# A change to a kernel

A Trainium2 kernel in Tile. Each change is traced through the code before it is run; then its result is given, and at the end why.

## The inputs

From the reference program:

~~~python
kernel_name = 'mk_xattn_ffn_d2_seqx_r2_a0cdf3'
~~~

The reference program's inputs, by name, type and shape:

~~~text
x: float32 [2, 2048, 512]
ctx_1024: float32 [2, 128, 512]
mask_BxS2_bf0: bool [2, 128]
mask_1x1xSxS2_bk0: bool [1, 1, 2048, 128]
L0_xattn_Wq: float32 [512, 1024]
L0_xattn_Wk: float32 [512, 1024]
L0_xattn_Wv: float32 [512, 1024]
L0_xattn_Wo: float32 [1024, 512]
L0_xattn_ln_g: float32 [512]
L0_xattn_ln_b: float32 [512]
L0_ffn_clip_x: float32 [1]
L0_ffn_clip_down: float32 [1]
L0_ffn_w_gate: float32 [1408, 512]
L0_ffn_w_up: float32 [1408, 512]
L0_ffn_w_down: float32 [512, 1408]
L1_xattn_Wq: float32 [512, 512]
L1_xattn_bq: float32 [512]
L1_xattn_Wk: float32 [512, 512]
L1_xattn_bk: float32 [512]
L1_xattn_Wv: float32 [512, 512]
L1_xattn_bv: float32 [512]
L1_xattn_Wo: float32 [512, 512]
L1_xattn_bo: float32 [512]
L1_ffn_Wg: float32 [512, 512]
L1_ffn_bg: float32 [512]
L1_ffn_We: float32 [8, 512, 512]
L1_ffn_be: float32 [8, 512]
~~~

## The kernel

This version passes the check below. Parts that the changes do not touch are left out, as marked.

~~~python
import math
from contextlib import ExitStack
import numpy as np
import concourse.bass as bass
import concourse.tile as tile
from concourse import bass_isa, mybir
from concourse._compat import with_exitstack
from concourse.masks import make_identity
F32 = mybir.dt.float32
BF16 = mybir.dt.bfloat16
I32 = mybir.dt.int32
U32 = mybir.dt.uint32
U8 = mybir.dt.uint8
I8 = mybir.dt.int8
AF = mybir.ActivationFunctionType
ALU = mybir.AluOpType
AX = mybir.AxisListType
PSUM = bass.MemoryType.PSUM
DRAM = bass.MemoryType.DRAM
P = 128
B, S, T, D = 2, 2048, 128, 512
ND = D // P
NT = B * S // P
TPB = S // P
H0, DH0 = 16, 64
E0 = H0 * DH0
NG = H0 // 4
GROK = 30.0
H1, DH1 = 16, 32
I = 1408
NI = I // P
NE = 8
EPS = 1e-5
DX = D + 4
NTA = 22
NJA = NTA - (NE - 1)
NJB = NT - NJA + NE - 1
RAISE = 4.0
NOWHERE = float(2**20)
QMAX = 127.0
MAGIC = 12582912.0
MASKED = 1e-9
B0 = 256
NB0 = B0 // P
BF = 512
NBF = BF // P
B1 = 256
NB1 = B1 // P
@with_exitstack
def two_layers(ctx: ExitStack, tc: tile.TileContext, a, out):
# ... lines 51 to 53 left out
    const = ctx.enter_context(tc.tile_pool(name="const", bufs=1))
    xres = ctx.enter_context(tc.tile_pool(name="xres", bufs=1))
    small = ctx.enter_context(tc.tile_pool(name="small", bufs=4))
    dram = ctx.enter_context(tc.tile_pool(name="dram", bufs=1, space=DRAM))
    def load(dst, src):
        nc.sync.dma_start(out=dst, in_=src)
    ident = const.tile([P, P], F32, name="ident")
    make_identity(nc, ident)
    minus_half = const.tile([P, 1], F32, name="minus_half")
    nc.vector.memset(minus_half, -0.5)
    raised = const.tile([P, 1], F32, name="raised")
    nc.vector.memset(raised, 0.0)
    nc.vector.memset(raised[:1, :], RAISE)
    xw = [xres.tile([P, DX], F32, name=f"x{n}") for n in range(NT)]
    xs = [x[:, :D] for x in xw]
    def variance(x):
        st = small.tile([P, nc.vector.BN_STATS_DIM], F32, name="st")
        nc.vector.bn_stats(out=st, in_=x)
        mv = small.tile([P, nc.vector.BN_AGGR_DIM], F32, name="mv")
        nc.vector.bn_aggr(out=mv, in_=st)
        return mv
    def rsqrt_eps(dst, var):
        ve = small.tile([P, 1], F32, name="ve")
        nc.vector.tensor_scalar(ve, var, EPS, None, ALU.add)
        nc.gpsimd.tensor_tensor(dst, ve, minus_half, ALU.pow)
    def center(dst, x, mean, scale):
        nc.vector.tensor_scalar(dst, x, mean, scale, ALU.subtract, ALU.mult)
    def norm(dst, x):
        mv = variance(x)
        r = small.tile([P, 1], F32, name="r")
        rsqrt_eps(r, mv[:, 1:2])
        center(dst, x, mv[:, 0:1], r)
    def transposed(psum, src, n=ND):
        pt = psum.tile([P, n, P], F32, name="pt", tag="m")
        for c in range(n):
            nc.tensor.transpose(pt[:, c, :], src[:, c * P : (c + 1) * P], ident)
        return pt
    ffd = ExitStack()
    ffdp = ffd.enter_context(tc.tile_pool(name="ffd", bufs=1, side="right"))
    wdT = ffdp.tile([P, NI, D], BF16, name="wdT")
    sd = ffdp.tile([P, ND], F32, name="sd")
    sdb = ffdp.tile([P, D], F32, name="sdb")
    hmax = ffdp.tile([P, NT // NBF * NI], F32, name="hmax")
    ffu = ExitStack()
    ffup = ffu.enter_context(tc.tile_pool(name="ffu", bufs=1, side="right"))
    wgT = ffup.tile([P, ND, I], BF16, name="wgT")
    wuT = ffup.tile([P, ND, I], BF16, name="wuT")
    sg = ffup.tile([P, NI], F32, name="sg")
    su = ffup.tile([P, NI], F32, name="su")
    identb = ffup.tile([P, P], BF16, name="identb")
    nc.vector.tensor_copy(identb, ident)
    ones = ffup.tile([P, P], F32, name="ones")
    nc.vector.memset(ones, 1.0)
    mean1 = ffup.tile([P, NT], F32, name="mean1")
    rstd1 = ffup.tile([P, NT], F32, name="rstd1")
    amax1 = ffup.tile([P, NT], F32, name="amax1")
    wqs = [pool.tile([P, 2, 2, D], F32, name=f"wq{i}") for i, pool in enumerate((ffdp, ffup))]
# ... lines 111 to 115 left out
    with ExitStack() as l0:
        w0 = l0.enter_context(tc.tile_pool(name="w0", bufs=1))
        psm = l0.enter_context(tc.tile_pool(name="psm", bufs=2, space=PSUM))
        psq = l0.enter_context(tc.tile_pool(name="psq", bufs=1, space=PSUM))
        pss = l0.enter_context(tc.tile_pool(name="pss", bufs=1, space=PSUM))
        kTe = w0.tile([P, NG, B * T], F32, name="kTe")
        kTo = w0.tile([P, NG, B * T], F32, name="kTo")
        vh = [w0.tile([P, H0, DH0], F32, name=f"vh{b}") for b in range(B)]
        lng = w0.tile([P, ND], F32, name="lng")
        lnb = w0.tile([P, ND], F32, name="lnb")
        pad = w0.tile([P, B], F32, name="pad")
        wo = w0.tile([P, E0 // P, D], F32, name="wo")
        wtmp = l0.enter_context(tc.tile_pool(name="wtmp", bufs=2))
        mid = l0.enter_context(tc.tile_pool(name="mid", bufs=2))
        order = [b * TPB + j * NB0 + t for j in range(TPB // NB0) for b in range(B) for t in range(NB0)]
        homes = order[-23:]
        cx = [xs[n] for n in homes[16:18]]
        kvT = [xs[n].rearrange("p (c t) -> p c t", c=2) for n in homes[18:20]]
        turns_k = [xs[n].rearrange("p (i b t) -> p i b t", i=2, b=B) for n in homes[20:22]]
        cosk, sink = (xs[homes[22]][:, i * T : (i + 1) * T] for i in range(2))
        padu = w0.tile([P, B], U8, name="padu")
        for b in range(B):
# ... lines 138 to 144 left out
        for name in ("L0_ffn_clip_x", "L0_ffn_clip_down"):
            clips[name] = w0.tile([P, 1], F32, name=f"clip_{name}")
            nc.scalar.dma_start(out=clips[name], in_=a[name].partition_broadcast(P))
        wk, wv = [], []
        for g in range(NG):
            wk.append([])
            for i in range(2):
                w = xs[homes[2 * g + i]]
                load(w, a["L0_xattn_Wk"][g, :, i * D : (i + 1) * D])
                wk[g].append(w.rearrange("p (c o f) -> p c o f", c=2, o=2))
        for n in order[:NB0]:
            load(xs[n], x_in[n])
        xnTs = {}
        def features_in(k):
            xnTs[k] = mid.tile([P, ND, B0], F32, name="xnT", bufs=3)
            load(xnTs[k], a["x_turned"][k // B, k % B])
        for c in range(ND):
            wv.append([])
            for f in range(E0 // D):
                w = xs[homes[8 + 2 * c + f]]
                load(w, a["L0_xattn_Wv"][c * P : (c + 1) * P, f * D : (f + 1) * D])
                wv[c].append(w)
        for i, w in enumerate(wqs):
            load(w, a["L0_xattn_Wq"][2 * i * P : 2 * (i + 1) * P].rearrange("(c p) o f -> p c o f", p=P))
        for n in order[NB0 : 2 * NB0]:
            load(xs[n], x_in[n])
        tabs = {}
        def tables_in(j):
            tabs[j] = []
            for name in ("rope_cos", "rope_sin"):
                tab = mid.tile([P, B0], F32, name=name)
                load(tab, a[name][:, j * B0 : (j + 1) * B0])
                tabs[j].append(tab)
        tables_in(0)
        load(wo, a["L0_xattn_Wo"].rearrange("(c p) f -> p c f", p=P))
        for n in order[2 * NB0 : -23]:
            load(xs[n], x_in[n])
        def context():
            mvs, rs = [], []
            for b in range(B):
                mvs.append(variance(cx[b]))
                rs.append(small.tile([P, 1], F32, name="r"))
# ... lines 187 to 189 left out
            for b in range(B):
                pt = transposed(psm, cx[b])
                for c in range(ND):
                    dst = kvT[c // 2][:, c % 2, b * T : (b + 1) * T]
                    if b == 0:
                        nc.scalar.activation(
                            dst, pt[:, c, :], AF.Identity, bias=lnb[:, c : c + 1], scale=lng[:, c : c + 1]
                        )
                    else:
                        nc.vector.tensor_scalar(
                            dst, pt[:, c, :], lng[:, c : c + 1], lnb[:, c : c + 1], ALU.mult, ALU.add
                        )
        def keys(g):
            pk = psm.tile([P, 2, B * T], F32, name="pk", tag="m")
# ... lines 204 to 209 left out
            for k, (par, tab) in enumerate(((0, cosk), (1, sink), (1, cosk), (0, sink))):
# ... lines 211 to 214 left out
                )
            nc.gpsimd.tensor_tensor(kTe[:, g, :].rearrange("p (b k) -> p b k", b=B), t[0], t[1], ALU.subtract)
            nc.gpsimd.tensor_tensor(kTo[:, g, :].rearrange("p (b k) -> p b k", b=B), t[2], t[3], ALU.add)
        def values(b, f):
            pv = psq.tile([P, D], F32, name="pv", tag="pw", bufs=NB0)
            for c in range(ND):
                nc.tensor.matmul(
                    pv, kvT[c // 2][:, c % 2, b * T : (b + 1) * T], wv[c][f], start=(c == 0), stop=(c == ND - 1)
                )
            h = D // DH0
            nc.scalar.copy(vh[b][:, f * h : (f + 1) * h, :], pv.rearrange("p (h e) -> p h e", e=DH0))
        def quantised(w, scale):
            cols = w.shape[1]
            am = small.tile([P, 1], F32, name="am")
            nc.vector.tensor_reduce(am, w, AX.X, ALU.max, apply_absolute_value=True)
            nc.vector.tensor_scalar(scale, am, 1.0 / QMAX, None, ALU.mult)
            inv = small.tile([P, 1], F32, name="inv")
            nc.vector.reciprocal(inv, scale)
            nc.vector.tensor_scalar(w, w, inv, MAGIC, ALU.mult, ALU.add)
            wb = wtmp.tile([P, cols], BF16, name=f"wb_{cols}", bufs=2 if cols == D else 1)
            nc.vector.tensor_scalar(wb, w, MAGIC, None, ALU.subtract)
            return wb
        def gate_up_in(name, i):
            w = wtmp.tile([P, D], F32, name="w_in", tag="w_in", bufs=1)
            load(w, a[name][i * P : (i + 1) * P, :])
            return w
        def gate_up(w, dst, scales, i):
            wb = quantised(w, scales[:, i : i + 1])
            def turn():
                nc.sync.dma_start(out=dst[:, :, i * P : (i + 1) * P], in_=wb, transpose=True)
            return turn
        def down_in(j):
            w = wtmp.tile([P, I], F32, name="w_down", tag="w_down", bufs=1)
            load(w, a["L0_ffn_w_down"][j * P : (j + 1) * P, :])
            return w
        def down(w, j):
            wb = quantised(w, sd[:, j : j + 1])
            def turn():
                nc.sync.dma_start(out=wdT[:, :, j * P : (j + 1) * P], in_=wb, transpose=True)
            return turn
        makes = [(gate_up_in, ("L0_ffn_w_gate", i), gate_up, (wgT, sg, i)) for i in range(NI)]
        makes += [(gate_up_in, ("L0_ffn_w_up", i), gate_up, (wuT, su, i)) for i in range(NI)]
# ... lines 257 to 261 left out
        stat_dram = dram.tile([len(blocks), NB0, 2, P], F32, name="stat_dram")
        sc = pss.tile([P, 4, 512], F32, name="sc")
        def normed(k):
            stats[k] = small.tile([P, NB0, 2], F32, name="stat")
            for t, n in enumerate(tiles[k]):
                mv = variance(xs[n])
                ve = small.tile([P, 1], F32, name="ve")
                nc.vector.tensor_scalar(ve, mv[:, 1:2], 1.0 + EPS, EPS * EPS, ALU.mult, ALU.add)
                nc.vector.tensor_copy(stats[k][:, t, 0:1], mv[:, 0:1])
                nc.gpsimd.tensor_tensor(stats[k][:, t, 1:2], ve, minus_half, ALU.pow)
            if k > 1:
                features_in(k)
                turned_in(k)
        def turned_in(k):
            nc.sync.dma_start(out=stat_dram[k].rearrange("t s p -> p (t s)"), in_=stats[k].rearrange("p t s -> p (t s)"))
            along[k] = mid.tile([P, NB0, 2, P], F32, name="along", bufs=1)
            load(along[k], stat_dram[k].partition_broadcast(P))
        def by_token(k, i, op, engine):
            x = xnTs[k].rearrange("p c (t q) -> p c t q", t=NB0)
            engine.tensor_tensor(x, x, along[k][:, :, i].unsqueeze(1).to_broadcast([P, ND, NB0, P]), op)
        def centered(k):
            by_token(k, 0, ALU.subtract, nc.gpsimd)
        def scaled(k):
            by_token(k, 1, ALU.mult, nc.vector)
        def first_blocks(k):
            xn = mid.tile([P, NB0, D], F32, name="xn", tag="xnT", bufs=3)
            for t, n in enumerate(tiles[k]):
                center(xn[:, t, :], xs[n], stats[k][:, t, 0:1], stats[k][:, t, 1:2])
            xnTs[k] = mid.tile([P, ND, B0], F32, name="xnT", bufs=3)
            def rest():
                for c0 in range(0, ND, 2):
                    pt = psm.tile([P, 2, B0], F32, name="pt", tag="m")
                    for c in range(2):
                        for t in range(NB0):
                            nc.tensor.transpose(
                                pt[:, c, t * P : (t + 1) * P], xn[:, t, (c0 + c) * P : (c0 + c + 1) * P], ident
                            )
                    affine(k, c0, pt)
            return rest
        def affine(k, c0, pt=None):
            for c in range(c0, c0 + 2):
                nc.scalar.activation(
                    xnTs[k][:, c, :], xnTs[k][:, c, :] if pt is None else pt[:, c - c0, :], AF.Identity, bias=lnb[:, c : c + 1], scale=lng[:, c : c + 1]
                )
        def queries(u, par):
            k, g = divmod(u, NG)
            j, b = blocks[k]
            if par == 0:
                if j not in tabs:
                    tables_in(j)
                ropes[u] = [mid.tile([P, B0], F32, name=f"rt{i}", bufs=1) for i in range(4)]
            pq, rt = psm.tile([P, B0], F32, name="pq", tag="m"), ropes[u]
            for c in range(ND):
                nc.tensor.matmul(
                    pq, wqs[c // 2][:, c % 2, par, g * P : (g + 1) * P], xnTs[k][:, c, :], start=(c == 0), stop=(c == ND - 1)
                )
            cos, sin = tabs[j]
            if par == 0:
                nc.vector.tensor_tensor(rt[0], pq, cos, ALU.mult)
                nc.vector.tensor_tensor(rt[1], pq, sin, ALU.mult)
                return
            qs[u] = [mid.tile([P, B0], F32, name=f"q{i}") for i in range(2)]
            nc.vector.tensor_tensor(rt[2], pq, sin, ALU.mult)
            nc.gpsimd.tensor_tensor(qs[u][0], rt[0], rt[2], ALU.subtract)
            nc.vector.tensor_tensor(rt[3], pq, cos, ALU.mult)
            nc.gpsimd.tensor_tensor(qs[u][1], rt[3], rt[1], ALU.add)
        def scores(u):
            k, g = divmod(u, NG)
# ... lines 330 to 337 left out
            prs[u] = pr = mid.tile([P, 4, B0], F32, name="pr")
            nc.scalar.activation(pr, sc[:, :, :B0], AF.Tanh, scale=1.0 / (math.sqrt(DH0) * GROK))
            nc.scalar.activation(pr, pr, AF.Exp, bias=pad[:, b : b + 1], scale=GROK)
            if j == 0:
                nc.gpsimd.affine_select(
# ... lines 343 to 345 left out
        def mixed(u):
            k, g = divmod(u, NG)
            b = blocks[k][1]
            atts[u] = mid.tile([P, 2, B0], F32, name="att")
            for at, lhs in enumerate((None, 0, 32)):
                for h in range(4):
                    nc.tensor.matmul(
                        sc[32 * h : 32 * h + 32, at, B0:],
                        ones[:, :32] if lhs is None else vh[b][:, 4 * g + h, lhs : lhs + 32],
                        prs[u][:, h, :], start=True, stop=True, tile_position=(0, 32 * h),
                    )
            rd = mid.tile([P, B0], F32, name="rd", bufs=1)
            nc.vector.reciprocal(rd, sc[:, 0, B0:])
            nc.vector.tensor_tensor(atts[u], sc[:, 1:3, B0:], rd.unsqueeze(1).to_broadcast([P, 2, B0]), ALU.mult)
        def projected(u, t):
            k, g = divmod(u, NG)
            if g == 0:
                pws[k, t] = psq.tile([P, D], F32, name="pw", tag="pw", bufs=NB0)
            pw = pws[k, t]
            for f in range(2):
                nc.tensor.matmul(
                    pw, atts[u][:, f, t * P : (t + 1) * P], wo[:, 2 * g + f, :],
                    start=(g == 0 and f == 0), stop=(g == NG - 1 and f == 1),
                )
        def finished(k, t):
            n = tiles[k][t]
            nc.vector.tensor_tensor(xs[n], xs[n], pws[k, t], ALU.add)
            mv = variance(xs[n])
            nc.vector.tensor_copy(mean1[:, n : n + 1], mv[:, 0:1])
            rsqrt_eps(rstd1[:, n : n + 1], mv[:, 1:2])
        def largest(k, t):
            n = tiles[k][t]
            xn = mid.tile([P, D], F32, name="xn1", bufs=1)
            center(xn, xs[n], mean1[:, n : n + 1], rstd1[:, n : n + 1])
            nc.vector.tensor_reduce(amax1[:, n : n + 1], xn, AX.X, ALU.max, apply_absolute_value=True)
        def steps_along(j):
            dg = wtmp.tile([P, P], F32, name="dg", bufs=1)
            nc.vector.tensor_scalar(dg, ident, sd[:, j : j + 1], None, ALU.mult)
            def rest():
                pd = psm.tile([P, P], F32, name="pdg", tag="m")
                nc.tensor.matmul(pd, ones, dg, start=True, stop=True)
                nc.scalar.copy(sdb[:, j * P : (j + 1) * P], pd)
            return rest
        turns, diags = {}, {}
        nblk = len(blocks)
        loaded = []
        E = mybir.EngineType
        with tc.manual_schedule(engines={E.PE, E.DVE, E.Activation, E.Pool}):
            context()
            for g in range(NG):
                keys(g)
                if g == 1:
                    normed(0)
                if g == 2:
                    turn = first_blocks(0)
# ... lines 401 to 405 left out
            values(1, 0)
            normed(1)
            queries(0, 1)
            values(1, 1)
            for n in homes:
                load(xs[n], x_in[n])
            queries(1, 0)
            queries(1, 1)
            for u in range(nu + 2):
# ... lines 415 to 423 left out
                if 0 < u <= nu:
                    mixed(u - 1)
                if u + 2 < nu:
                    queries(u + 2, 1)
# ... lines 428 to 460 left out
                if g == 0:
                    if 0 < k < nblk - 1:
                        scaled(k + 1)
                    if k + 2 < nblk:
                        normed(k + 2)
                if u == NG:
                    for name, clip in clips.items():
                        kept[name] = const.tile([P, 1], F32, name=f"kept_{name}")
# ... lines 469 to 475 left out
    sched = ctx.enter_context(ExitStack())
    sched.enter_context(tc.manual_schedule(engines={mybir.EngineType.PE}))
    x_dram = dram.tile([NT * P, DX], F32, name="x_dram")
    h_dram = dram.tile([NT, P, NI, P], F32, name="h_dram")
    l1 = ctx.enter_context(ExitStack())
    w1 = l1.enter_context(tc.tile_pool(name="w1", bufs=1, reuse_waits="tile"))
    at = l1.enter_context(ExitStack())
    wa = at.enter_context(tc.tile_pool(name="wa", bufs=1, reuse_waits="tile"))
    wq1 = wa.tile([P, ND, D], F32, name="wq1")
    wo1 = wa.tile([P, ND, D], F32, name="wo1")
    kT1 = wa.tile([P, ND, B * T], F32, name="kT1")
    v1 = [wa.tile([P, D], F32, name=f"v1_{b}") for b in range(B)]
    wgate = wa.tile([P, ND, D], F32, name="wgate")
    rowadd = w1.tile([P, D], F32, name="rowadd")
    bq = wa.tile([P, ND], F32, name="bq")
    bob = wa.tile([P, D], F32, name="bob")
    masks = wa.tile([P, TPB, T], U8, name="masks")
    ones1 = wa.tile([P, DH1], F32, name="ones1")
    def table(shape, pattern, base=0, channel=0, dtype=BF16):
        ti = w1.tile([P, *shape], I32, name="ti", tag="ti")
        nc.gpsimd.iota(ti, pattern=pattern, base=base, channel_multiplier=channel)
        t = w1.tile([P, *shape], dtype, name=f"t{len(tables)}")
        tables.append(t)
        nc.vector.tensor_copy(t, ti)
        return t
    tables = []
    iota_e = table([NE], [[1, NE]], dtype=F32)
# ... lines 503 to 506 left out
    before = w1.tile([P, P], BF16, name="before")
    nc.vector.memset(before, 1.0)
    nc.gpsimd.affine_select(
        out=before, in_=before, pattern=[[1, P]], compare_op=ALU.is_ge, fill=0.0, base=-1, channel_multiplier=-1
    )
    onesb = w1.tile([P, P], BF16, name="onesb")
    nc.vector.memset(onesb, 1.0)
    hot = w1.tile([P, NT, NE], BF16, name="hot")
    cum = w1.tile([P, NT + 1, NE], BF16, name="cum")
    nc.vector.memset(cum[:, 0, :], 0.0)
    def act_step(psum, name, column_maxima):
        m = small.tile([P, 1], F32, name="m")
        nc.vector.tensor_reduce(m, column_maxima, AX.X, ALU.max)
        mb = small.tile([P, P], F32, name="mb", bufs=1)
        nc.vector.tensor_copy(mb, m.to_broadcast([P, P]))
        pm = psum.tile([P, P], F32, name="pm", tag="m")
        nc.tensor.transpose(pm, mb, ident)
        gm = small.tile([P, 1], F32, name="gm")
        nc.vector.tensor_reduce(gm, pm, AX.X, ALU.max)
        step = const.tile([P, 1], F32, name=f"step_{name}")
        nc.vector.tensor_scalar(step, gm, kept[name], 1.0 / QMAX, ALU.mult, ALU.mult)
        inv = const.tile([P, 1], F32, name=f"inv_{name}")
        nc.vector.reciprocal(inv, step)
        return step, inv
    with ExitStack() as up:
        psm = up.enter_context(tc.tile_pool(name="psm_ff", bufs=2, space=PSUM))
        psg = up.enter_context(tc.tile_pool(name="psg_ff", bufs=3, space=PSUM))
        work = up.enter_context(tc.tile_pool(name="ffwork", bufs=3, reuse_waits="tile"))
        kv = up.enter_context(tc.tile_pool(name="kv1", bufs=1, reuse_waits="tile"))
        ctxT = kv.tile([P, ND, B * T], F32, name="ctxT")
        bk = kv.tile([P, ND], F32, name="bk")
        bvb = kv.tile([P, D], F32, name="bvb")
# ... lines 539 to 547 left out
        def keys(f):
            pk = psm.tile([P, B * T], F32, name="pk", tag="m")
            for c in range(ND):
                nc.tensor.matmul(
                    pk, wk1[:, c, f * P : (f + 1) * P], ctxT[:, c, :], start=(c == 0), stop=(c == ND - 1)
                )
            nc.scalar.activation(kT1[:, f, :], pk, AF.Identity, bias=bk[:, f : f + 1])
        def values(b):
            pv = psm.tile([P, D], F32, name="pv", tag="m")
            for c in range(ND):
                nc.tensor.matmul(
                    pv, ctxT[:, c, b * T : (b + 1) * T], wv1[:, c, :], start=(c == 0), stop=(c == ND - 1)
                )
            def rest():
                nc.scalar.copy(v1[b], pv)
                nc.gpsimd.tensor_tensor(v1[b], v1[b], bvb, ALU.add)
            return rest
        for f in range(2):
            keys(f)
        sx, isx = act_step(psm, "L0_ffn_clip_x", amax1)
        for f in range(2, ND):
            keys(f)
        rsx = kv.tile([P, NT], F32, name="rsx")
        nc.vector.tensor_scalar(rsx, rstd1, isx, None, ALU.mult)
        gsc = kv.tile([P, NI], F32, name="gsc")
        nc.vector.tensor_scalar(gsc, sg, sx, None, ALU.mult)
        usc = kv.tile([P, NI], F32, name="usc")
        nc.vector.tensor_scalar(usc, su, sx, None, ALU.mult)
        xqs, xqTs = {}, {}
        def quantised_x(n):
            xi = work.tile([P, D], I8, name="xi", bufs=2)
            center(xi, xs[n], mean1[:, n : n + 1], rsx[:, n : n + 1])
            xqs[n] = work.tile([P, D], BF16, name="xq", bufs=4)
            nc.vector.tensor_copy(xqs[n], xi)
        def turned_x(n):
            blk, t = divmod(n, NBF)
            if t == 0:
                xqTs[blk] = work.tile([P, ND, BF], BF16, name="xqT", bufs=2)
            if blk > 0:
                nc.sync.dma_start(out=xqTs[blk][:, :, t * P : (t + 1) * P], in_=xqs[n], transpose=True)
                return
            pt = psm.tile([P, ND, P], BF16, name="ptx", tag="m")
            for c in range(ND):
                nc.tensor.transpose(pt[:, c, :], xqs[n][:, c * P : (c + 1) * P], identb)
            nc.scalar.copy(xqTs[blk][:, :, t * P : (t + 1) * P], pt)
        for n in range(NBF):
            quantised_x(n)
# ... lines 595 to 599 left out
        vrow = kv.tile([nq, P], F32, name="vrow")
        load(vrow[: NE * ND, :], a["L1_ffn_be"].rearrange("e (q f) -> (e q) f", f=P))
        load(vrow[NE * ND :, :], a["L1_ffn_bg"].rearrange("(q f) -> q f", f=P))
        wrow = kv.tile([nq, ND, P], F32, name="wrow")
# ... lines 604 to 607 left out
        nc.vector.tensor_tensor(wrow[:, 0, :], wrow[:, 0, :], wrow[:, 1, :], ALU.add)
        nc.vector.tensor_scalar(vrow, vrow, 1.0 / (ND * RAISE), None, ALU.mult)
        nc.vector.scalar_tensor_tensor(vrow, wrow[:, 0, :], -1.0 / ND, vrow, ALU.mult, ALU.add)
        v_dram = dram.tile([NE + 1, D], F32, name="v_dram")
        nc.sync.dma_start(out=v_dram.rearrange("e (q f) -> (e q) f", f=P), in_=vrow)
        load(rowadd, v_dram[NE].partition_broadcast(P))
        for c in range(ND):
            nc.gpsimd.tensor_tensor(wgate[:, c, :], wgate[:, c, :], rowadd, ALU.add)
        for blk in range(NT // NBF):
            for i in range(NI):
                pg = psg.tile([P, BF], F32, name="pg")
                pu = psg.tile([P, BF], F32, name="pu")
                for w, dst in ((wgT, pg), (wuT, pu)):
                    for c in range(ND):
                        nc.tensor.matmul(
                            dst, w[:, c, i * P : (i + 1) * P], xqTs[blk][:, c, :],
                            start=(c == 0), stop=(c == ND - 1),
                        )
                gate = work.tile([P, BF], F32, name="gate")
                nc.scalar.activation(gate, pg, AF.Silu, scale=gsc[:, i : i + 1])
                h = work.tile([P, NBF, P], F32, name="h", bufs=4)
                hf = h.rearrange("p t q -> p (t q)")
                nc.vector.scalar_tensor_tensor(hf, pu, usc[:, i : i + 1], gate, ALU.mult, ALU.mult)
                col = blk * NI + i
                nc.vector.tensor_reduce(hmax[:, col : col + 1], hf, AX.X, ALU.max, apply_absolute_value=True)
                nc.sync.dma_start(
                    out=h_dram[blk * NBF : (blk + 1) * NBF, :, i, :].rearrange("t p q -> p t q"), in_=h
                )
                t, odd = divmod(i, 2)
                n = (blk + 1) * NBF + t
                if t < NBF and n < NT:
                    if odd == 0:
                        quantised_x(n)
                if i >= 3 and i % 2 == 1:
                    n = (blk + 1) * NBF + (i - 3) // 2
                    if n < NT:
                        turned_x(n)
            if blk == 1:
                load(h_first, h_dram[0])
        E = mybir.EngineType
        sched.close()
        sched.enter_context(tc.manual_schedule(engines={E.PE, E.DVE, E.Activation, E.Pool}))
        rest = values(0)
        sh, ish = act_step(psm, "L0_ffn_clip_down", hmax)
        rest()
        rest = values(1)
        nc.scalar.activation(hi_first, h_first, AF.Identity, scale=ish)
        nc.vector.tensor_scalar(sdb, sdb, sh, None, ALU.mult)
        rest()
    ffu.close()
    psm = l1.enter_context(tc.tile_pool(name="psm_l1", bufs=4, space=PSUM))
    pss = l1.enter_context(tc.tile_pool(name="pss_l1", bufs=1, space=PSUM))
    big = at.enter_context(tc.tile_pool(name="big1", bufs=1))
    mid = at.enter_context(tc.tile_pool(name="mid1", bufs=2))
    dwn = ExitStack()
    work = dwn.enter_context(tc.tile_pool(name="ffdown", bufs=2, side="right", reuse_waits="tile"))
    his, hbs = {0: hi_first}, {}
    def rounded(n):
        if 0 < n < NT:
            h = work.tile([P, NI, P], F32, name="hq", bufs=3)
            load(h, h_dram[n])
            his[n] = work.tile([P, NI, P], I8, name="hi")
            nc.scalar.activation(his[n], h, AF.Identity, scale=ish)
    def widened(n):
        if n < NT:
            hbs[n] = work.tile([P, NI, P], BF16, name="hb")
            nc.vector.tensor_copy(hbs[n], his[n])
    def down(n):
        py = psm.tile([P, D], F32, name="py", tag="m")
        for i in range(NI):
            nc.tensor.matmul(py, hbs[n][:, i, :], wdT[:, i, :], start=(i == 0), stop=(i == NI - 1))
        y = work.tile([P, D], F32, name="y")
        nc.vector.tensor_tensor(y, py, sdb, ALU.mult)
        nc.gpsimd.tensor_tensor(xs[n], xs[n], y, ALU.add)
    scs, xTs, qTs, keeps, ss_, sums, pTs_, os_ = {}, {}, {}, {}, {}, {}, {}, {}
    xn1s = {}
    def center_by(dst, x, mean, r):
        nc.vector.scalar_tensor_tensor(dst, x, mean, r.to_broadcast([P, D]), ALU.subtract, ALU.mult)
    def normed(n):
        mv = variance(xs[n])
        r = small.tile([P, 1], F32, name="r")
        rsqrt_eps(r, mv[:, 1:2])
        def rest():
            xn1s[n] = mid.tile([P, D], F32, name="xn1")
            center_by(xn1s[n], xs[n], mv[:, 0:1], r)
        return rest
    def turned1(n):
        blk, t = divmod(n, NB1)
        if t == 0:
            xTs[blk] = big.tile([P, ND, B1], F32, name="xT1")
        pt = transposed(psm, xn1s[n])
        nc.scalar.copy(xTs[blk][:, :, t * P : (t + 1) * P], pt)
    def queries(blk, fs):
        if blk not in qTs:
            qTs[blk] = mid.tile([P, ND, B1], F32, name="qT1")
        for f in fs:
            pq = psm.tile([P, B1], F32, name="pq", tag="m")
            for c in range(ND):
                nc.tensor.matmul(
                    pq, wq1[:, c, f * P : (f + 1) * P], xTs[blk][:, c, :], start=(c == 0), stop=(c == ND - 1)
                )
            nc.scalar.activation(
                qTs[blk][:, f, :], pq, AF.Identity, bias=bq[:, f : f + 1], scale=1.0 / math.sqrt(DH1)
            )
    def kept_keys(n):
        keeps[n] = mid.tile([P, T], F32, name="keep", bufs=1)
        nc.vector.tensor_scalar(keeps[n], masks[:, n % TPB, :], -1.0, 1.0, ALU.mult, ALU.add)
    def scores(n):
        b, qT, t = n // TPB, qTs[n // NB1], n % NB1
        sc = scs[n] = pss.tile([P, 4, 4, T], F32, name="sc1")
        for c in range(4):
            for r in range(4):
                rows = slice(32 * r, 32 * r + 32)
                nc.tensor.matmul(
                    sc[:, r, c, :], qT[rows, c, t * P : (t + 1) * P], kT1[rows, c, b * T : (b + 1) * T],
                    start=True, stop=True, tile_position=(32 * r, 0),
                )
        ss_[n] = []
        for half in range(2):
            s = big.tile([P, 8, T], F32, name=f"s1_{half}")
# ... lines 728 to 731 left out
            mx = small.tile([P, 8], F32, name="mx")
            nc.vector.tensor_reduce(mx, s, AX.X, ALU.max, negate=True)
            ss_[n].append((s, mx))
    def exponentials(n):
        sums[n] = small.tile([P, 16], F32, name="sums")
        for half, (s, mx) in enumerate(ss_[n]):
            for h in range(8):
                accum = {"accum_out": sums[n][:, 8 + h : 9 + h]} if half else {}
                nc.scalar.activation(s[:, h, :], s[:, h, :], AF.Exp, bias=mx[:, h : h + 1], **accum)
    def shares(n, half):
        s, sm = ss_[n][half][0], sums[n][:, 8 * half : 8 * half + 8]
        if half == 0:
            nc.vector.tensor_reduce(sm, s, AX.X, ALU.add)
        rs = small.tile([P, 8], F32, name="rs")
        nc.vector.reciprocal(rs, sm)
        nc.gpsimd.tensor_tensor(s, s, rs.unsqueeze(2).to_broadcast([P, 8, T]), ALU.mult)
    def turned(n):
        pTs_[n] = pTs = []
        for r in range(4):
            s = ss_[n][r // 2][0][:, 4 * (r % 2) : 4 * (r % 2) + 4, :]
            pt = transposed(psm, s.rearrange("p h k -> p (h k)"))
            nc.scalar.copy(s, pt)
            pTs.append(s)
    def mixed(n):
        b, pTs = n // TPB, pTs_[n]
        po = psm.tile([P, 4, P], F32, name="po1", tag="m")
        for c in range(4):
            for r in range(4):
                h = 4 * c + r
                nc.tensor.matmul(
                    po[32 * r : 32 * r + 32, c, :], v1[b][:, h * DH1 : (h + 1) * DH1], pTs[r][:, c, :],
                    start=True, stop=True, tile_position=(0, 32 * r),
                )
        os_[n] = mid.tile([P, 4, P], F32, name="oT", bufs=1)
        nc.scalar.copy(os_[n], po)
    def biased(n):
        nc.gpsimd.tensor_tensor(xs[n], xs[n], bob, ALU.add)
    def projected(n):
        pw = psm.tile([P, D], F32, name="pw1", tag="m")
        for c in range(ND):
            nc.tensor.matmul(pw, os_[n][:, c, :], wo1[:, c, :], start=(c == 0), stop=(c == ND - 1))
        nc.vector.tensor_tensor(xs[n], xs[n], pw, ALU.add)
    xn2, xn2T, pls, picks = {}, {}, {}, {}
    def normed2(n):
        mv = variance(xs[n])
        nc.vector.tensor_copy(xw[n][:, D : D + 1], mv[:, 0:1])
        r = xw[n][:, D + 1 : D + 2]
        rsqrt_eps(r, mv[:, 1:2])
        xn2[n] = mid.tile([P, D], F32, name="xn2", bufs=1)
        return lambda: center_by(xn2[n], xs[n], mv[:, 0:1], r)
    def turned2(n):
        pt = transposed(psm, xn2[n])
        xn2T[n] = mid.tile([P, ND, P], F32, name="xnT1", bufs=1)
        nc.scalar.activation(xn2T[n], pt, AF.Identity, bias=raised)
    def logits(n):
        pl = pls[n] = psm.tile([P, D], F32, name="pl", tag="m")
        for c in range(ND):
            nc.tensor.matmul(pl, xn2T[n][:, c, :], wgate[:, c, :], start=(c == 0), stop=(c == ND - 1))
        m8 = small.tile([P, 8], F32, name="m8")
        nc.vector.max(out=m8, in_=pl)
        negm = small.tile([P, 1], F32, name="negm")
        nc.vector.tensor_scalar(negm, m8[:, 0:1], -1.0, None, ALU.mult)
        i8 = small.tile([P, 8], U32, name="i8")
        nc.vector.max_index(out=i8, in_max=m8, in_values=pl)
        picks[n] = negm, i8
    def gated(n):
        negm, i8 = picks[n]
        pe = small.tile([P, 1], F32, name="pe1")
        nc.scalar.activation(
            scs[min(n + 2, NT - 1)][:, 0].rearrange("p c k -> p (c k)"), pls[n], AF.Exp, bias=negm, accum_out=pe
        )
        ei = small.tile([P, 1], U32, name="ei")
        nc.vector.tensor_scalar(ei, i8[:, 0:1], NE - 1, None, ALU.bitwise_and)
        ef = small.tile([P, 1], F32, name="ef")
        nc.vector.tensor_copy(ef, ei)
        nc.vector.tensor_scalar(hot[:, n, :], iota_e, ef, None, ALU.is_equal)
        nc.gpsimd.tensor_tensor(cum[:, n + 1, :], cum[:, n, :], hot[:, n, :], ALU.add)
        nc.vector.memset(xw[n][:, D + 3 : D + 4], 0.0)
        def rest():
            nc.vector.reciprocal(xw[n][:, D + 2 : D + 3], pe)
            nc.sync.dma_start(out=x_dram[n * P : (n + 1) * P, :], in_=xw[n])
        return rest
    def part(n, shape, dtype=F32, at=0):
        size = math.prod(shape)
        v = xw[n][:, at : at + (size * mybir.dt.size(dtype) + 3) // 4]
        if dtype is not F32:
            v = v.bitcast(dtype)[:, :size]
        if len(shape) == 1:
            return v
        names = "abc"[: len(shape)]
        return v.rearrange(f"p ({' '.join(names)}) -> p {' '.join(names)}", **dict(zip(names, shape)))
    def floor_div(dst, src, by, up=0):
        nc.vector.tensor_scalar(dst, src, 1.0 / by, (up - (by - 1) / 2.0) / by, ALU.mult, ALU.add)
        nc.vector.tensor_scalar(dst, dst, MAGIC, MAGIC, ALU.add, ALU.subtract)
    def along(k):
        return part(16, [NE], at=NE * k)
    lim, tile_of = along(0), {}
    def sums_up_to(src, k):
        rows = [along(k), along(k + 1)]
        cur, shift = None, 1
        while shift < NE:
            a_, b_ = (src if cur is None else rows[cur]), rows[0 if cur is None else 1 - cur]
            nc.vector.tensor_copy(b_[:, :shift], a_[:, :shift])
            nc.vector.tensor_tensor(b_[:, shift:], a_[:, shift:], a_[:, : NE - shift], ALU.add)
            cur, shift = (0 if cur is None else 1 - cur), 2 * shift
        return rows[cur]
    def routing(first):
        nt, nj = (NTA, NJA) if first else (NT, NJB)
        hotf = hot[:, :nt, :].rearrange("p n e -> p (n e)")
        prank = psm.tile([P, nt, NE], F32, name="prank", tag="m")
        prf = prank.rearrange("p n e -> p (n e)")
        nc.tensor.matmul(prf, before, hotf, start=True, stop=False)
        nc.tensor.matmul(prf, onesb, cum[:, :nt, :].rearrange("p n e -> p (n e)"), start=False, stop=True)
        pc = psm.tile([P, NE], F32, name="pcnt", tag="m")
        nc.tensor.matmul(pc, onesb, cum[:, nt, :], start=True, stop=True)
        rank = part(15, [nt, NE])
        nc.vector.tensor_copy(rank, prank)
        cnt, tl, base = along(1), along(2), along(3)
        nc.vector.tensor_copy(cnt, pc)
        yield
        if first:
            floor_div(tl, cnt, P)
            end = sums_up_to(tl, 4)
# ... lines 855 to 870 left out
        )
        k = 18 if first else 19
        tef = part(k, [nj])
        nc.vector.tensor_reduce(tef, le, AX.X, ALU.add)
# ... lines 875 to 878 left out
        limb = lim.unsqueeze(1).to_broadcast([P, nt, NE])
        nc.vector.tensor_tensor(slot, rank, limb, ALU.is_ge if first else ALU.is_lt)
        nc.vector.scalar_tensor_tensor(slot, slot, NOWHERE, rank, ALU.mult, ALU.add)
        nc.vector.tensor_tensor(slot, slot, base.unsqueeze(1).to_broadcast([P, nt, NE]), ALU.add)
# ... lines 883 to 911 left out
        pi = psm.tile([P, 2, nj], F32, name="pid", tag="m")
# ... lines 913 to 920 left out
        for j in range(nj):
            j_ = j if first else NJA + j
            tile_of[j_] = te[0:1, j : j + 1], tok[:, j : j + 1], row[:, j : j + 1]
    out_rows = out.rearrange("b t d -> (b t) d")
    NJ = NJA + NJB
    ring = {}
    def gathered(j):
        if j < NJ:
            nc.gpsimd.indirect_dma_start(
                out=xw[j % 6], out_offset=None, in_=x_dram[: (NTA if j < NJA else NT) * P, :],
                in_offset=bass.IndirectOffsetOnAxis(ap=tile_of[j][2], axis=0),
            )
    def centered_x(j):
        if j < NJ:
            x = xw[j % 6]
            center(part(6 + j % 3, [D]), x[:, :D], x[:, D : D + 1], x[:, D + 1 : D + 2])
    def turned_x2(j):
        if j < NJ:
            pt = transposed(psm, part(6 + j % 3, [D]))
            ring[j] = part(9 + j % 3, [ND, P])
            nc.scalar.activation(ring[j], pt, AF.Identity, bias=raised)
    def expert(j):
        te, tok, _ = tile_of[j]
# ... lines 944 to 946 left out
        pz = psm.tile([P, D], F32, name="pz", tag="m")
        for c in range(ND):
            nc.tensor.matmul(pz, ring[j][:, c, :], we[:, bass.ds(e, 1), c, :], start=(c == 0), stop=(c == ND - 1))
        centered_x(j + 2)
        x, acc = xw[j % 6], part(12 + j % 3, [D])
        nc.scalar.activation(acc, pz, AF.Relu, scale=x[:, D + 2 : D + 3])
        nc.vector.tensor_tensor(acc, acc, x[:, :D], ALU.add)
        nc.gpsimd.indirect_dma_start(
            out=out_rows, out_offset=bass.IndirectOffsetOnAxis(ap=tok, axis=0),
            in_=acc, in_offset=None, bounds_check=NT * P - 1, oob_is_err=False,
        )
    nblk = NT // NB1
    held = 4
    widened(0)
    rounded(1)
    rests = []
    for n in range(NT - held):
        rounded(n + 2)
        widened(n + 1)
        for rest in rests:
            rest()
        down(n)
        rests = []
        if n == NT - held - 6:
            rests = [normed(t) for t in range(NB1)]
        if n == NT - held - 5:
            for t in range(NB1):
                turned1(t)
        if n >= NT - held - 4:
            f = n - NT + held + 4
            queries(0, range(f, f + 1))
        if n == NT - held - 2:
            rests = [normed(NB1 + t) for t in range(NB1)]
        if n == NT - held - 1:
            for t in range(NB1):
                turned1(NB1 + t)
    kept_keys(0)
    widened(NT - held + 1)
    for n in range(NT - held + 2, NT):
        rounded(n)
    route = None
    for n in range(NT):
        blk, t = n // NB1, n % NB1
        ahead = blk + 1 < nblk
        fs = range(t * ND // NB1, (t + 1) * ND // NB1)
        if n > 0:
            biased(n - 1)
        rest1 = normed((blk + 2) * NB1 + t) if blk + 2 < nblk else None
        scores(n)
        if ahead:
            queries(blk + 1, fs[:1])
        exponentials(n)
        if n == 0:
            for i in range(NT - held, NT - held + 2):
                down(i)
                widened(i + 2)
# ... lines 1003 to 1008 left out
        if n > 0:
            projected(n - 1)
            normed2(n - 1)()
        rest = gated(n - 2) if n > 1 else None
        if n + 1 < NT:
            kept_keys(n + 1)
        if ahead:
            queries(blk + 1, fs[1:])
        if n == 0:
            for i in range(NT - held + 2, NT):
                down(i)
            dwn.close()
            ffd.close()
            moe = ctx.enter_context(tc.tile_pool(name="moe", bufs=1, side="right"))
            we = moe.tile([P, NE, ND, D], F32, name="we")
            for e in range(NE):
                load(we[:, e], a["L1_ffn_We"][e].rearrange("(c p) f -> p c f", p=P))
        if 4 <= n < 4 + 2 * NE:
            e, half = divmod(n - 4, 2)
            if half == 0:
                load(rowadd, v_dram[e].partition_broadcast(P))
            for c in range(2 * half, 2 * half + 2):
                nc.gpsimd.tensor_tensor(we[:, e, c, :], we[:, e, c, :], rowadd, ALU.add)
        if not ahead:
            expert(n - NT + NB1)
        turned(n)
        if rest:
            rest()
        if n > 0:
            turned2(n - 1)
        mixed(n)
        if t == NB1 - 1 and blk + 2 < nblk:
            for t in range(NB1):
                turned1((blk + 2) * NB1 + t)
        if n == NTA + 2:
            route = routing(True)
        if route:
            for _ in range(3 if n == NTA + 2 else 2):
                if next(route, route) is route:
                    route = None
                    for j in range(4):
                        gathered(j)
                    break
        if n == NT - NB1 - 1:
            for j in range(2):
                centered_x(j)
            turned_x2(0)
    biased(NT - 1)
    projected(NT - 1)
    normed2(NT - 1)()
    logits(NT - 2)
    gated(NT - 2)()
# ... lines 1061 to 1072 left out
def kernel(**inputs):
# ... lines 1074 to 1089 left out
    angle = np.arange(S, dtype=np.float32)[None, :] * np.tile(freq, 4)[:, None]
# ... lines 1091 to 1094 left out
    for name, v in arrays.items():
        v = np.ascontiguousarray(v)
        sent[f"in_{name}"] = v
        aps[name] = nc.dram_tensor(f"in_{name}", v.shape, mybir.dt.from_np(v.dtype), kind="ExternalInput").ap()
    out = nc.dram_tensor("out_x", (B, S, D), F32, kind="ExternalOutput").ap()
    with tile.TileContext(nc) as tc:
        two_layers(tc, aps, out)
    r = run_bass_kernel_spmd(nc, [sent], core_ids=[0])
    return r.results[0]["out_x"]
~~~

## The check

Each version is built for the chip and then run in the instruction-level simulator with its race detector on. The run must end, and the outputs must be finite and agree with the reference within bounds. A version can fail by a data race, a semaphore race, a deadlock, NaN or inf, wrong values, a read of memory that it has not written, or a refusal by the build. The simulator fills memory that was never written with NaN and refuses most reads of bytes that still belong to an earlier tile. Tile gives a tile its slot at its first write; tiles of one tag take their slots in the order in which the code first writes them, while other ready work may be reordered; a deadlock over slots is found when the kernel is built.

## Change 1, to the kernel above

~~~diff
--- before.py
+++ after.py
@@ -11,6 +11,7 @@
 I32 = mybir.dt.int32
 U32 = mybir.dt.uint32
 U8 = mybir.dt.uint8
+U16 = mybir.dt.uint16
 I8 = mybir.dt.int8
 AF = mybir.ActivationFunctionType
 ALU = mybir.AluOpType
@@ -683,6 +684,19 @@
     xn1s = {}
     def center_by(dst, x, mean, r):
         nc.vector.scalar_tensor_tensor(dst, x, mean, r.to_broadcast([P, D]), ALU.subtract, ALU.mult)
+    def split(x):
+        planes = mid.tile([P, 2 * D], U16, name="planes")
+        nc.gpsimd.tensor_copy(
+            planes.rearrange("p (h f) -> p h f", h=2), x.bitcast(U16).rearrange("p (f h) -> p h f", h=2)
+        )
+        nc.sync.dma_start(
+            out=x.bitcast(BF16).rearrange("p (b q) -> p b q", q=P), in_=planes.bitcast(BF16), transpose=True
+        )
+    def joined(dst, x):
+        nc.scalar.copy(
+            dst.bitcast(U16).rearrange("p c (q h) -> p h c q", h=2),
+            x.bitcast(U16).rearrange("p (h c q) -> p h c q", h=2, c=ND),
+        )
     def normed(n):
         mv = variance(xs[n])
         r = small.tile([P, 1], F32, name="r")
@@ -690,13 +704,13 @@
         def rest():
             xn1s[n] = mid.tile([P, D], F32, name="xn1")
             center_by(xn1s[n], xs[n], mv[:, 0:1], r)
+            split(xn1s[n])
         return rest
     def turned1(n):
         blk, t = divmod(n, NB1)
         if t == 0:
             xTs[blk] = big.tile([P, ND, B1], F32, name="xT1")
-        pt = transposed(psm, xn1s[n])
-        nc.scalar.copy(xTs[blk][:, :, t * P : (t + 1) * P], pt)
+        joined(xTs[blk][:, :, t * P : (t + 1) * P], xn1s[n])
     def queries(blk, fs):
         if blk not in qTs:
             qTs[blk] = mid.tile([P, ND, B1], F32, name="qT1")
@@ -778,11 +792,15 @@
         r = xw[n][:, D + 1 : D + 2]
         rsqrt_eps(r, mv[:, 1:2])
         xn2[n] = mid.tile([P, D], F32, name="xn2", bufs=1)
-        return lambda: center_by(xn2[n], xs[n], mv[:, 0:1], r)
+        def rest():
+            center_by(xn2[n], xs[n], mv[:, 0:1], r)
+            first = xn2[n].rearrange("p (c q) -> p c q", c=ND)[:, :, 0:1]
+            nc.gpsimd.tensor_scalar(first, first, RAISE, None, ALU.add)
+            split(xn2[n])
+        return rest
     def turned2(n):
-        pt = transposed(psm, xn2[n])
         xn2T[n] = mid.tile([P, ND, P], F32, name="xnT1", bufs=1)
-        nc.scalar.activation(xn2T[n], pt, AF.Identity, bias=raised)
+        joined(xn2T[n], xn2[n])
     def logits(n):
         pl = pls[n] = psm.tile([P, D], F32, name="pl", tag="m")
         for c in range(ND):
@@ -967,16 +985,15 @@
             rest()
         down(n)
         rests = []
-        if n == NT - held - 6:
+        if n == NT - held - 9:
             rests = [normed(t) for t in range(NB1)]
         if n == NT - held - 5:
             for t in range(NB1):
                 turned1(t)
+            rests = [normed(NB1 + t) for t in range(NB1)]
         if n >= NT - held - 4:
             f = n - NT + held + 4
             queries(0, range(f, f + 1))
-        if n == NT - held - 2:
-            rests = [normed(NB1 + t) for t in range(NB1)]
         if n == NT - held - 1:
             for t in range(NB1):
                 turned1(NB1 + t)
@@ -1034,9 +1051,9 @@
         turned(n)
         if rest:
             rest()
+        mixed(n)
         if n > 0:
             turned2(n - 1)
-        mixed(n)
         if t == NB1 - 1 and blk + 2 < nblk:
             for t in range(NB1):
                 turned1((blk + 2) * NB1 + t)
~~~

### Trace

1. The diff, hunk by hunk.
 - `U16` is added as a name.
 - `split` adds a pool tag `planes` in `mid` (bufs=2, [128, 1024] uint16, 2048 B each), a Pool copy and an SP transposing DMA onto `x` itself. `joined` adds an Activation copy.
 - `normed.rest` calls `split`. `turned1` drops its PE transposes and PSUM tile.
 - `normed2` returns a function that centres, adds RAISE on Pool, and splits. `turned2` uses `joined`.
 - In the prologue the first pair of `normed` moves from n == 22 to n == 19, and the second pair from n == 26 to n == 23.
 - In the main loop `mixed(n)` comes before `turned2(n - 1)`.

2. Does the halving arithmetic invert? `x.bitcast(U16)` has 1024 columns, and column 2f+h holds half h of feature f. `planes` takes it at h*512+f. The transpose has output [128, 8, 128] from input [128, 1024], the same form as `out=wdT[:, :, j * P : (j + 1) * P], in_=wb, transpose=True`, whose use fixes out[p, b, q] = in[q, b*128+p]. For b = 4h+c, x then holds at (h, c, q) the half h of feature 128c+p of token q. `joined` reads `(h c q)` and writes `c (q h)`: element (c, q) gets its low half at h=0 and its high half at h=1. Partition p of `dst[:, c, q]` is feature 128c+p, which is what the PE transpose gave. The layout agrees.

3. Do the copies keep bits? The Pool copy goes uint16 to uint16, and the Activation copy likewise. Compute is fp32, and every integer up to 65535 is exact below 2^24. The halves are read as integers, so no NaN pattern arises there. All operands are in SBUF, so the narrow-write rule of PSUM does not apply. `joined` has three free dims (h, c, q) on each side, within a 4-D pattern with its partition dim.

4. Is the transposing DMA legal? By the Trainium skill's DMA page it must be issued from SP or ACT, write SBUF, use a 2-byte dtype, have a partition count that is a multiple of 16 and be 32-byte aligned. Here it is `nc.sync`, SBUF to SBUF, BF16, 128 partitions, with blocks of 256 B. Two streams transposing at once corrupt each other; every printed transpose is on `nc.sync`, so there is one stream. The gathers later are plain indirect DMAs without transpose.

5. Can BF16 views of low halves trip a finite check? A low half has an all-ones BF16 exponent in about 1 of 256 values, so such patterns do pass through the DMA. A transpose moves bytes without a cast, and both consumers read uint16. No output or arithmetic sees a NaN. Whether the simulator examines DMA bytes as BF16 is not shown; this remains a risk, not a finding.

6. In-place destination: `split` overwrites `x` while `planes` is the DMA source, so source and destination are disjoint. The DMA writes x after the Pool read of x (WAR) and after `center_by` (WAW), and the Activation read follows it (RAW). Tile records all three through the tile's accesses. For `planes`, the third write waits for the DMA that reads the first slot, and that DMA depends only on earlier instructions.

7. RAISE: formerly `bias=raised` added 4.0 to partition 0 only, which is feature 128c for each c. Now `first` is columns 0, 128, 256 and 384 of all tokens, [128, 4, 1], with 4.0 added in fp32 before the transpose. It is the same sum at the same elements. Pool reads and writes SBUF only. `raised` is still used in `turned_x2`.

8. Prologue by hand: NT=32, held=4, so n runs 0..27.
 - n=19: `normed(0)`, `normed(1)` compute statistics; xs[0] and xs[1] were finished by `down(0)`, `down(1)`.
 - n=20: the rests write xn1 slots 0 and 1 and split.
 - n=23: `turned1(0)`, `turned1(1)` read both and write xTs[0]; then `normed(2)`, `normed(3)`.
 - n=24: the rests take the xn1 slots freed at n=23, then `queries(0, 0)`.
 - n=27: `queries(0, 3)` precedes `turned1(2)`, which takes the single `xT1` slot for xTs[1]. All readers of xTs[0] are earlier in the code.

 `mv` and `r` have four buffers, and two of each are live from 19 to 20; no other `variance` comes between. This closes.

9. Main loop. For n=0, `normed(4)` takes an xn1 slot released at n=27; where `rest1` is called is left out. At n=1, `turned1(4)`, `turned1(5)` come at the end; the last such trip is n=27, for 30 and 31. For xn2 (bufs=1), `normed2(n-1)()` first writes after `turned2(n-2)` of the preceding trip. xnT1 (bufs=1) is written by `turned2(n-1)`, now after `mixed(n)`; `logits(n-2)` lies in left-out lines, and `gated(n-2)` already needs its `picks` earlier in the trip, so its read precedes. At the end `turned2(30)` in trip 31 precedes `normed2(31)()`. The swap with `mixed` only moves an Activation copy behind `os_`.

10. Deadlock over SP: the split DMAs wait on Pool, which waits on DVE. The `hq` loads wait for Activation to release a slot. Every engine order follows the code, and each wait points backwards, so no cycle is seen.

11. Space. `planes` adds 4096 B. In the main loop with `we` open: xres 66560, wa 37024, big 12288, mid 23040, `we` 65536, together 204448. const is about 768, small about 2944, printed w1 about 3648 (rowadd 2048, hot 512, cum 544, before and onesb 512, iota_e 32). The sum is 211808 against about 208 KiB. About 1,000 B remain for `ti`, the left-out tables and perhaps `hi_first` (1408 B) if it does not live in `ffdp`. During the down phase the right side is 21888 + 29440 = 51328, less than `we`, so the `we` phase binds. The total cannot be formed from printed lines; it is close, and a refusal is possible.

12. Weighing. Layout, bits, slots and order all close. Two risks stay open: the tight space (H, met first, at the build) and a finite check on BF16 views (E). Neither is certain. The riskiest new access is the in-place transposing DMA onto `x`, closed by `in_=planes.bitcast(BF16)` being a separate tile and by Tile's dependencies on x. The forecast is a pass with moderate confidence.

Verdict before the run: it passes the check (chance of passing: 64 in 100).

### Result

The version produced NaN or inf.

~~~text
NonfiniteError: planes_7217 has 253 nan elements, 0.193023681640625%
~~~

## Trying a fix

Step 5 left this open. `planes` has 131072 elements, of which 253 are 0.193 percent. Its 65536 low halves, read through `planes.bitcast(BF16)`, should hold about 254 NaN patterns, since 254 of 65536 codes are NaN. The transfer must name these integers as U16.

~~~diff
--- before.py
+++ after.py
@@ -691,5 +691,5 @@
         )
         nc.sync.dma_start(
-            out=x.bitcast(BF16).rearrange("p (b q) -> p b q", q=P), in_=planes.bitcast(BF16), transpose=True
+            out=x.bitcast(U16).rearrange("p (b q) -> p b q", q=P), in_=planes, transpose=True
         )
     def joined(dst, x):
~~~

Both sides now carry the dtype that the Pool copy writes and `joined` reads, so no half is taken for a float; bytes, slots and space stay equal. The new risk is the build: the Trainium skill's DMA page names bf16 and fp16 as the 2-byte types of the ucode transpose path, so uint16 may be refused. Wrong values or a race could also have been hidden. A pass is somewhat more likely than not. Chance of passing: 66 in 100.

The patched version passed the check.

The run confirms that a `U16` view on both sides clears the NaN report and that this build takes a uint16 transpose; no second fault showed. The same bytes still move in the same order, so the patch only quiets the check, while the program does the same as before. It gives up no overlap and no part of the change. The patched version was not run on a chip.

## Why change 1 failed

Finiteness is judged under the dtype of the operand's view, and not only at the outputs. This is read from the message, which names an intermediate tile, and from the repair, which changed nothing but the dtype.

Before the change, `turned1` and `turned2` moved whole fp32 values by PE transposes, and the printed DMA transposes carried real bf16 numbers.

A chip would likely be unharmed (not run): source and destination shared a dtype, so there was no cast.

The trace in hindsight. Step 5 reached the place and the rate, "about 1 of 256 values", then set it aside with "this remains a risk, not a finding". It leaned on outputs and arithmetic, though the check as stated lists NaN or inf as a failure of its own, apart from the outputs. Multiplying the rate by the 128 × 512 low halves of a tile would have shown that such patterns are all but certain to occur, in every `split`. The printed `in_=planes.bitcast(BF16)` beside a tile declared `U16` was enough to show a float-typed operand full of arbitrary bits.

Step 12 named this after space and called neither certain. Step 11's printed sums recount correctly (211808 of about 208 KiB). Its possible refusal is refuted by the failing run, which reached a finiteness error, and by the patched version, which allocates the same tiles. Step 10's "Every engine order follows the code" is too wide: the printed `manual_schedule` calls name PE, DVE, Activation and Pool but not SP, so ready DMAs on SP may be reordered. The fault did not turn on this.

To carry over. When a change moves raw halves of fp32 values, check the dtype of every operand view, DMA operands included: a bf16 view of low halves holds NaN patterns in about 254 of 65536 elements, which this finiteness check reports when a DMA reads them through that view, even if no arithmetic uses them.
